# A change to a kernel

A Trainium2 kernel in Tile for eight cores. Each change is traced through the code before it is run; then its result is given, and at the end why.

## The inputs

From the reference program:

~~~python
kernel_name = 'mk_xattn_seq_d1_seqx_r4_0fcf36'
~~~

The reference program's inputs, by name, type and shape, before any split over the cores:

~~~text
x: bfloat16 [16, 256, 512]
ctx_2048: bfloat16 [16, 256, 512]
L0_xattn_Wq: bfloat16 [256, 256]
L0_xattn_Wk: bfloat16 [256, 256]
L0_xattn_Wv: bfloat16 [256, 256]
L0_xattn_Wo: bfloat16 [256, 256]
L0_xattn_ln_q_g: bfloat16 [256]
L0_xattn_ln_q_b: bfloat16 [256]
L0_xattn_ln_kv_g: bfloat16 [256]
L0_xattn_ln_kv_b: bfloat16 [256]
L0_xattn_ffn_ln_g: bfloat16 [256]
L0_xattn_ffn_ln_b: bfloat16 [256]
L0_xattn_W1: bfloat16 [256, 512]
L0_xattn_b1: bfloat16 [512]
L0_xattn_W2: bfloat16 [512, 256]
L0_xattn_b2: bfloat16 [256]
~~~

## The kernel

This version passes the check below. Lines that stand in the diff are not repeated here, as marked.

~~~python
import math
import numpy as np
import ml_dtypes
import concourse.bass as bass
import concourse.tile as tile
from concourse import mybir
from concourse.libnrt import get_dma_mask_from_physical, logical_to_physical_core_id
BF = mybir.dt.bfloat16
F32 = mybir.dt.float32
I32 = mybir.dt.int32
ALU = mybir.AluOpType
ACT = mybir.ActivationFunctionType
AX = mybir.AxisListType
ET = mybir.EngineType
C, T, H, DH, NB = 256, 512, 16, 16, 2
EPS = 1e-5
SAFE_QK2 = 57600.0
def input_shard_spec():
    ax = ("core_a", "core_b", "hbm")
    return {"x": (ax, None, None), "ctx_2048": (ax, None, None)}
def _consts():
    pos = np.arange(T, dtype=np.float64)[:, None]
    div = np.exp(np.arange(0, C, 2, dtype=np.float64) * (-math.log(10000.0) / C))
    ang = pos * div
    pe = np.zeros((T, C))
    pe[:, 0::2] = np.sin(ang)
    pe[:, 1::2] = np.cos(ang)
    pe = pe.T.reshape(2, 128, T).transpose(1, 0, 2).reshape(128, 2 * T)
    ident = np.eye(128)
    mean = np.full((128, 128), 1.0 / C)
    ones = np.ones((128, 128))
# ... lines 32 to 76 stand in the diff
        w1 = cst.tile([128, 2, 2 * C], BF, name="w1")
        w2 = cst.tile([128, 4, C], BF, name="w2")
        nc.sync.dma_start(out=wo[:], in_=W["Wo"].rearrange("(k p) c -> p k c", p=128))
# ... lines 80 to 385 stand in the diff
                me = int(arm) % 128
                if rank:
                    cc.remote_dma(
                        land[i][:, rank, :], ob[i][:].rearrange("p k t -> p (k t)"), remote_sem=cc.sems[i],
                        pid=to % 8, routing_id=arm.pa.rid, dma_engine_mask=get_dma_mask_from_physical(me, to),
                    )
                else:
                    cc.wait_entry_barrier(synchronizes=[land[i][:]])
                    tot = 0
                    for r in range(1, 8):
# ... lines 396 to 423 stand in the diff
~~~

## The check

Each version is built for the chip and then run in the instruction-level simulator with its race detector on. The run must end, and the outputs must be finite and agree with the reference within bounds. A version can fail by a data race, a semaphore race, a deadlock, NaN or inf, wrong values, a read of memory that it has not written, or a refusal by the build. The simulator fills memory that was never written with NaN and refuses most reads of bytes that still belong to an earlier tile. Tile gives a tile its slot at its first write; tiles of one tag take their slots in the order in which the code first writes them, while other ready work may be reordered; a deadlock over slots is found when the kernel is built. The race detector takes semaphore waits and drains, with what follows from them, as order. Queue order serves between TensorE's matmuls and transposes, except in the row-tile case below; on another engine it does not order a compute instruction's write after an earlier compute instruction's read, whatever the distance. It also counts as data races, when nothing orders them, two engines on one PSUM bank and 32-partition quadrant, reads included; two matmuls from different row tiles of one tiling mode into one bank and quadrant; and two Pool instructions in which different Q7 cores both read or both write the same 16 partitions, the cores being counted from each operand's start partition. A wait on an engine's compute instruction covers its earlier compute instructions. Most reads of SBUF or PSUM bytes last written under another tensor's name are refused, padding included.

## Change 1, to the kernel above

~~~diff
--- before.py
+++ after.py
@@ -32,45 +32,60 @@
     blk = np.zeros((128, 8))
     blk[np.arange(128), np.arange(128) // 16] = 1.0
     small = np.concatenate([ident, mean, ones, blk], axis=1)
-    return pe.astype(ml_dtypes.bfloat16), small.astype(ml_dtypes.bfloat16)
+    return pe.astype(ml_dtypes.bfloat16), small.astype(ml_dtypes.bfloat16), blk.astype(np.float32)
 def kernel(tc: tile.TileContext, ins: dict, outs: list) -> None:
     nc = tc.nc
     W = {k.replace("L0_xattn_", ""): v for k, v in ins.items()}
     x_d, c_d, out_d = ins["x"], ins["ctx_2048"], outs[0]
-    pe_np, small_np = _consts()
+    pe_np, small_np, mask_np = _consts()
     pe_d, small_d = nc.inline_tensor(pe_np, name="pe_tab"), nc.inline_tensor(small_np, name="small_tab")
+    mask_d = nc.inline_tensor(mask_np, name="mask_tab")
     from contextlib import ExitStack
     with ExitStack() as es:
         pool = lambda name, bufs, **k: es.enter_context(tc.tile_pool(name=name, bufs=bufs, **k))
         cst = pool("cst", 1)
         wk = pool("wk", 2)
-        pp = pool("pp", 8)
+        pp = pool("pp", 10)
         psS = pool("psS", 3, space=bass.MemoryType.PSUM)
         psV = pool("psV", 1, space=bass.MemoryType.PSUM)
         psM = pool("psM", 1, space=bass.MemoryType.PSUM)
-        land = [cst.tile([128, 8, 2 * n], BF, name=f"land{i}") for i, n in enumerate((T, T // 2, T // 2))]
+        pieces = [(0, 0, T), (1, 0, 384), (1, 384, 128)]
+        land = [cst.tile([128, 8, 2 * n], BF, name=f"land{i}") for i, (_, _, n) in enumerate(pieces)]
         cc = es.enter_context(
             tc.collective(replica_groups=[list(range(8))], shared_outs=[l[:] for l in land], sems=3)
         )
-        xr, cr = [], []
-        for b in range(NB):
-            xr.append(cst.tile([128, 2, T], BF, name=f"xr{b}"))
-            cr.append(cst.tile([128, 2, T], BF, name=f"cr{b}"))
+        es.enter_context(tc.manual_schedule(engines={ET.Activation}))
+        mm = nc.tensor.matmul
+        V, G, A = nc.vector, nc.gpsimd, nc.scalar
+        xr = [cst.tile([128, 2, T], BF, name=f"xr{b}") for b in range(NB)]
+        cr = [cst.tile([128, 2, T], BF, name=f"cr{b}") for b in range(NB)]
         pe = cst.tile([128, 2, T], BF, name="pe")
         small = cst.tile([128, 392], BF, name="small")
+        mask = cst.tile([128, 8], F32, name="mask")
+        wqkv = cst.tile([128, 2, 3, C], BF, name="wqkv")
+        vec = {}
         view = lambda d, b: d[b].rearrange("(k p) t -> p k t", p=128)
-        nc.sync.dma_start(out=cr[0][:], in_=view(c_d, 0))
-        nc.sync.dma_start(out=pe[:], in_=pe_d[:].rearrange("p (k t) -> p k t", k=2))
-        nc.sync.dma_start(out=xr[0][:], in_=view(x_d, 0))
-        nc.scalar.dma_start(out=small[:], in_=small_d[:])
-        wqkv = cst.tile([128, 2, 3, C], BF, name="wqkv")
-        for i, n in ((1, "Wk"), (0, "Wq"), (2, "Wv")):
-            nc.scalar.dma_start(out=wqkv[:, :, i, :], in_=W[n].rearrange("(k p) c -> p k c", p=128))
-        vec = {}
-        for n in ("ln_kv_g", "ln_q_g", "ln_q_b", "ln_kv_b", "ffn_ln_g", "ffn_ln_b", "b1", "b2"):
+        ldw = lambda eng, i, n: eng.dma_start(out=wqkv[:, :, i, :], in_=W[n].rearrange("(k p) c -> p k c", p=128))
+        def ldv(n):
             k = 4 if n == "b1" else 2
             vec[n] = cst.tile([128, k], BF, name="v_" + n)
-            nc.gpsimd.dma_start(out=vec[n][:], in_=W[n].rearrange("(k p) -> p k", p=128))
+            G.dma_start(out=vec[n][:], in_=W[n].rearrange("(k p) -> p k", p=128))
+        nc.sync.dma_start(out=xr[0][:], in_=view(x_d, 0))
+        A.dma_start(out=pe[:], in_=pe_d[:].rearrange("p (k t) -> p k t", k=2))
+        nc.sync.dma_start(out=cr[0][:], in_=view(c_d, 0))
+        A.dma_start(out=small[:], in_=small_d[:])
+        ldw(nc.sync, 0, "Wq")
+        ldw(A, 1, "Wk")
+        for n in ("ln_q_g", "ln_kv_g", "ln_q_b"):
+            ldv(n)
+        ldw(nc.sync, 2, "Wv")
+        G.dma_start(out=mask[:], in_=mask_d[:])
+        dum = cst.tile([128, 4], F32, name="dum")
+        neghalf = cst.tile([128, 4], F32, name="neghalf")
+        V.memset(neghalf[:], -0.5)
+        A.activation(dum[:], neghalf[:], ACT.Exp)
+        for n in ("ln_kv_b", "ffn_ln_g", "ffn_ln_b", "b1", "b2"):
+            ldv(n)
         nc.sync.dma_start(out=cr[1][:], in_=view(c_d, 1))
         nc.sync.dma_start(out=xr[1][:], in_=view(x_d, 1))
         wo = cst.tile([128, 2, C], BF, name="wo")
@@ -80,306 +95,366 @@
         nc.sync.dma_start(out=w1[:], in_=W["W1"].rearrange("(k p) c -> p k c", p=128))
         nc.sync.dma_start(out=w2[:], in_=W["W2"].rearrange("(k p) c -> p k c", p=128))
         ident, meanm, ones, blk = (small[:, 0:128], small[:, 128:256], small[:, 256:384], small[:, 384:392])
-        neghalf = cst.tile([128, 4], F32, name="neghalf")
-        nc.gpsimd.memset(neghalf[:], -0.5)
-        QT = [cst.tile([128, 4, T], BF, name=f"QT{b}") for b in range(NB)]
-        KT = [cst.tile([128, 4, T], BF, name=f"KT{b}") for b in range(NB)]
+        QM = [cst.tile([128, H, T], BF, name=f"QM{b}") for b in range(NB)]
+        KA = [[cst.tile([128, T], BF, name=f"KA{b}{e}") for e in range(2)] for b in range(NB)]
+        KB = [[cst.tile([128, T], BF, name=f"KB{b}{e}") for e in range(2)] for b in range(NB)]
         VA = [cst.tile([128, 4, H, 17], BF, name=f"VA{b}") for b in range(NB)]
         for b in range(NB):
-            nc.gpsimd.memset(KT[b][:], 1.0)
-            nc.gpsimd.memset(QT[b][:], 0.0)
-            nc.gpsimd.memset(VA[b][:], 1.0)
-        mm = nc.tensor.matmul
+            for e in range(2):
+                G.memset(KB[b][e][:], 1.0)
+            G.memset(VA[b][:], 1.0)
         def misc(shape, dt=F32, big=False):
             if big:
                 return psS.tile(shape, dt, name="S")
             return psM.tile(shape, dt, name="M")
         wc = cst.tile([128, 2, 3, C], BF, name="wc")
         w1c = cst.tile([128, 2, 2 * C], BF, name="w1c")
-        bias = cst.tile([128, 8], F32, name="bias")
+        bq = cst.tile([128, 2], F32, name="bq")
         b1f = cst.tile([128, 4], F32, name="b1f")
         b2f = cst.tile([128, 2], F32, name="b2f")
         gf = cst.tile([128, 2], F32, name="gf")
         bqf = cst.tile([128, 2], F32, name="bqf")
         bvc = cst.tile([128, 2], BF, name="bvc")
-        def centre(dst, src, g, n, big):
+        def centre(dst, src, g, n, ps):
             wg = wk.tile([128, 2, n], BF, name="wg", tag=f"wg{n}")
             for k in range(2):
-                nc.vector.tensor_scalar(wg[:, k, :], src[:, k], g[:, k : k + 1], None, ALU.mult)
-            ps = misc([128, n], big=big)
-            for k in range(2):
-                mm(ps[:], meanm, wg[:, k, :], start=k == 0, stop=k == 1)
-            for k in range(2):
-                nc.vector.tensor_tensor(dst[:, k], wg[:, k, :], ps[:], ALU.subtract)
-        def prep_qkv():
-            for i, g in ((1, "ln_kv_g"), (0, "ln_q_g"), (2, "ln_kv_g")):
-                centre(wc[:, :, i, :], wqkv[:, :, i, :], vec[g], C, True)
-            ps = misc([128, 2, 2], big=True)
-            for hh in range(2):
+                V.tensor_scalar(wg[:, k, :], src[:, k], g[:, k : k + 1], None, ALU.mult)
+            for k in range(2):
+                mm(ps, meanm, wg[:, k, :], start=k == 0, stop=k == 1)
+            for k in range(2):
+                V.tensor_tensor(dst[:, k], wg[:, k, :], ps, ALU.subtract)
+        def matvec(ps, w, v, n):
+            for m in range(n):
                 for k in range(2):
-                    mm(ps[:, 0, hh : hh + 1], wqkv[:, k, 0, hh * 128 : hh * 128 + 128], vec["ln_q_b"][:, k : k + 1],
-                       start=k == 0, stop=k == 1)
-            nc.vector.tensor_copy(bias[:, 0:2], ps[:, 0, :])
+                    mm(ps[:, m : m + 1], w[:, k, m * 128 : m * 128 + 128], v[:, k : k + 1], start=k == 0, stop=k == 1)
         def prep_rest():
-            centre(w1c, w1, vec["ffn_ln_g"], 2 * C, False)
+            ps = misc([128, T])
+            centre(w1c, w1, vec["ffn_ln_g"], 2 * C, ps[:])
             yield
             ps = misc([128, 8])
-            for hh in range(2):
-                for k in range(2):
-                    mm(ps[:, hh : hh + 1], wqkv[:, k, 2, hh * 128 : hh * 128 + 128], vec["ln_kv_b"][:, k : k + 1],
-                       start=k == 0, stop=k == 1)
-            for m in range(4):
-                for k in range(2):
-                    mm(ps[:, 2 + m : 3 + m], w1[:, k, m * 128 : m * 128 + 128], vec["ffn_ln_b"][:, k : k + 1],
-                       start=k == 0, stop=k == 1)
-            nc.vector.tensor_copy(bvc[:], ps[:, 0:2])
-            nc.vector.tensor_tensor(b1f[:], ps[:, 2:6], vec["b1"][:], ALU.add)
-            nc.vector.tensor_copy(b2f[:], vec["b2"][:])
+            matvec(ps[:, 0:2], wqkv[:, :, 2, :], vec["ln_kv_b"], 2)
+            matvec(ps[:, 2:6], w1, vec["ffn_ln_b"], 4)
+            V.tensor_copy(bvc[:], ps[:, 0:2])
+            V.tensor_tensor(b1f[:], ps[:, 2:6], vec["b1"][:], ALU.add)
+            V.tensor_copy(b2f[:], vec["b2"][:])
             yield
             ps = misc([128, 2])
-            for hh in range(2):
-                for k in range(2):
-                    mm(ps[:, hh : hh + 1], wo[:, k, hh * 128 : hh * 128 + 128], bvc[:, k : k + 1], start=k == 0, stop=k == 1)
-            nc.vector.tensor_copy(gf[:], vec["ln_q_g"][:])
-            nc.vector.tensor_tensor(bqf[:], ps[:], vec["ln_q_b"][:], ALU.add)
-            yield
-        def stats(xp, n, big, sq_eng):
-            sq = wk.tile([128, 2, T], BF, name="sq")
-            if sq_eng == "act":
-                nc.scalar.activation(sq[:, :, :n], xp, ACT.Square)
-            elif sq_eng == "dve":
-                nc.vector.tensor_tensor(sq[:, :, :n], xp, xp, ALU.mult)
-            else:
-                nc.gpsimd.tensor_tensor(sq[:, :, :n], xp, xp, ALU.mult)
-            nt = n // 128
-            ps = misc([128, 2, 4], big=big)
+            matvec(ps, wo, bvc, 2)
+            V.tensor_copy(gf[:], vec["ln_q_g"][:])
+            V.tensor_tensor(bqf[:], ps[:], vec["ln_q_b"][:], ALU.add)
+            yield
+        def stat_mm(ps, xp, sq, n):
             for i, src in enumerate((xp, sq)):
-                for t in range(nt):
+                for t in range(n // 128):
                     for k in range(2):
                         mm(ps[:, i, t : t + 1], src[:, k, t * 128 : t * 128 + 128], meanm[:, 0:1], start=k == 0, stop=k == 1)
-            st = wk.tile([128, 2, 4], F32, name="st")
-            nc.vector.tensor_copy(st[:, :, :nt], ps[:, :, :nt])
+        def rstd(ps, n):
+            nt = n // 128
+            st = wk.tile([128, 2, 4], F32, name="st", bufs=4)
+            V.tensor_copy(st[:, :, :nt], ps[:, :, :nt])
             nm2 = wk.tile([128, 4], F32, name="nm2")
-            nc.vector.scalar_tensor_tensor(nm2[:, :nt], st[:, 0, :nt], -1.0, st[:, 0, :nt], ALU.mult, ALU.mult)
+            V.scalar_tensor_tensor(nm2[:, :nt], st[:, 0, :nt], -1.0, st[:, 0, :nt], ALU.mult, ALU.mult)
             ve = wk.tile([128, 4], F32, name="ve")
-            nc.vector.scalar_tensor_tensor(ve[:, :nt], st[:, 1, :nt], EPS, nm2[:, :nt], ALU.add, ALU.add)
+            V.scalar_tensor_tensor(ve[:, :nt], st[:, 1, :nt], EPS, nm2[:, :nt], ALU.add, ALU.add)
             rs = wk.tile([128, 4], F32, name="rs", bufs=4)
-            nc.gpsimd.tensor_tensor(rs[:, :nt], ve[:, :nt], neghalf[:, :nt], ALU.pow)
+            G.tensor_tensor(rs[:, :nt], ve[:, :nt], neghalf[:, :nt], ALU.pow)
             return st, rs
         def bcast(ps, col, n):
             dg = wk.tile([128, T], BF, name="dg")
             for t in range(n // 128):
-                nc.vector.tensor_scalar(dg[:, t * 128 : t * 128 + 128], ident, col[:, t : t + 1], None, ALU.mult)
+                V.tensor_scalar(dg[:, t * 128 : t * 128 + 128], ident, col[:, t : t + 1], None, ALU.mult)
             mm(ps, ones, dg[:, :n], start=True, stop=True)
-        qn = [cst.tile([128, 2, T], BF, name=f"qn{b}") for b in range(NB)]
-        flag = [cst.tile([1, 1], I32, name=f"flag{b}") for b in range(NB)]
-        sqq = [cst.tile([128, 2, 2, T], BF, name=f"sqq{b}") for b in range(NB)]
-        def repack(dst, src):
-            for g in range(4):
-                lo = 64 * (g % 2)
-                for j in range(4):
-                    nc.sync.dma_start(
-                        out=dst[32 * j : 32 * j + 16, g, :],
-                        in_=src[lo + 16 * j : lo + 16 * j + 16, g // 2, :],
-                    )
-        def pre(b, big):
-            eng = "act" if big else "pool"
-            v = nc.vector if big else nc.gpsimd
-            cp = wk.tile([128, 2, T], BF, name="cp")
-            xp = wk.tile([128, 2, T], BF, name="xp")
-            v.tensor_tensor(cp[:], cr[b][:], pe[:], ALU.add)
-            v.tensor_tensor(xp[:], xr[b][:], pe[:], ALU.add)
-            st, rs = stats(cp, T, big, eng)
-            yield
-            ps = misc([128, T], big=big)
-            bcast(ps[:], rs, T)
-            bck = wk.tile([128, T], BF, name="bck")
-            nc.vector.tensor_copy(bck[:], ps[:])
-            yield
-            kc = wk.tile([128, 2, T], BF, name="kc")
-            for hh in range(2):
-                ps = misc([128, T], big=big)
-                for k in range(2):
-                    mm(ps[:], wc[:, k, 1, hh * 128 : hh * 128 + 128], cp[:, k, :], start=k == 0, stop=k == 1)
-                nc.vector.tensor_tensor(kc[:, hh, :], ps[:], bck[:], ALU.mult)
-                yield
-            repack(KT[b], kc)
-            st, rsx = stats(xp, T, big, eng)
-            yield
-            mr = wk.tile([128, 4], F32, name="mr")
-            nc.vector.tensor_tensor(mr[:], st[:, 0, :], rsx[:], ALU.mult)
-            bcx = wk.tile([128, 2, T], BF, name="bcx")
-            for i, col in enumerate((rsx, mr)):
-                ps = misc([128, T], big=big)
-                bcast(ps[:], col, T)
-                nc.vector.tensor_copy(bcx[:, i, :], ps[:])
-                yield
-            qc = wk.tile([128, 2, T], BF, name="qc")
-            for hh in range(2):
-                ps = misc([128, T], big=big)
-                for k in range(2):
-                    mm(ps[:], wc[:, k, 0, hh * 128 : hh * 128 + 128], xp[:, k, :], start=k == 0, stop=k == 1)
-                qt = wk.tile([128, T], BF, name="qt")
-                nc.vector.tensor_tensor(qt[:], ps[:], bcx[:, 0, :], ALU.mult)
-                nc.vector.tensor_scalar(qc[:, hh, :], qt[:], bias[:, hh : hh + 1], None, ALU.add)
-                yield
-            repack(QT[b], qc)
+        def proj(ps, i, e, src):
+            for k in range(2):
+                mm(ps, wc[:, k, i, e * 128 : e * 128 + 128], src[:, k, :], start=k == 0, stop=k == 1)
+        rq = [cst.tile([128, 2, T], BF, name=f"rq{b}") for b in range(NB)]
+        bcs = [cst.tile([128, 3, T], BF, name=f"bcs{b}") for b in range(NB)]
+        qcs = [cst.tile([128, 2, T], BF, name=f"qc{b}") for b in range(NB)]
+        cp = [cst.tile([128, 2, T], BF, name=f"cp{b}") for b in range(NB)]
+        xp = [cst.tile([128, 2, T], BF, name=f"xp{b}") for b in range(NB)]
+        prod = cst.tile([1, 2], F32, name="prod")
+        flag = cst.tile([1, 1], I32, name="flag")
+        def k_done(b, e):
+            G.tensor_copy(KB[b][e][64:128, :], KA[b][e][64:128, :])
+        def q_heads(b, e, qt, hs):
+            for j in hs:
+                V.tensor_scalar(QM[b][:, 8 * e + j, :], qt, bq[:, e : e + 1], mask[:, j : j + 1], ALU.add, ALU.mult)
+        def q_done(b, e, qt):
+            V.tensor_scalar(qcs[b][:, e, :], qt, bq[:, e : e + 1], None, ALU.add)
+        def job_k(b, e):
+            ps = misc([128, T])
+            proj(ps[:], 1, e, cp[b])
+            V.tensor_tensor(KA[b][e][:], ps[:], bcs[b][:, 0, :], ALU.mult)
+            k_done(b, e)
+            yield
+        def job_q(b, e):
+            ps = misc([128, T])
+            proj(ps[:], 0, e, xp[b])
+            qt = wk.tile([128, T], BF, name="qt")
+            V.tensor_tensor(qt[:], ps[:], bcs[b][:, 1, :], ALU.mult)
+            q_heads(b, e, qt[:], range(4))
+            yield
+            q_heads(b, e, qt[:], range(4, 8))
+            q_done(b, e, qt[:])
+            yield
+        def job_v(b, rs):
             for tt in range(2):
-                ps = misc([128, 2, C], big=big)
+                ps = misc([128, 2, C])
                 for t in range(2):
                     kt = tt * 2 + t
                     for k in range(2):
-                        mm(ps[:, t, :], cp[:, k, kt * 128 : kt * 128 + 128], wc[:, k, 2, :], start=k == 0, stop=k == 1)
+                        mm(ps[:, t, :], cp[b][:, k, kt * 128 : kt * 128 + 128], wc[:, k, 2, :], start=k == 0, stop=k == 1)
                 for t in range(2):
                     kt = tt * 2 + t
-                    nc.vector.tensor_scalar(
+                    V.tensor_scalar(
                         VA[b][:, kt, :, 0:16], ps[:, t, :].rearrange("p (h d) -> p h d", h=H), rs[:, kt : kt + 1], None, ALU.mult
                     )
                 yield
-            for k in range(2):
-                v.tensor_tensor(qn[b][:, k, :], xp[:, k, :], bcx[:, 0, :], ALU.mult)
-                v.tensor_tensor(qn[b][:, k, :], qn[b][:, k, :], bcx[:, 1, :], ALU.subtract)
-            nc.gpsimd.tensor_tensor(sqq[b][:, 0], qc[:], qc[:], ALU.mult)
-            nc.gpsimd.tensor_tensor(sqq[b][:, 1], kc[:], kc[:], ALU.mult)
-            ps = misc([128, 2, 4, 2, 8], big=big)
+        def job_mr(b, st, rsx):
+            mr = wk.tile([128, 4], F32, name="mr")
+            V.tensor_tensor(mr[:], st[:, 0, :], rsx[:], ALU.mult)
+            ps = misc([128, T])
+            bcast(ps[:], mr, T)
+            V.tensor_copy(bcs[b][:, 2, :], ps[:])
+            yield
+        def job_res(b):
+            for k in range(2):
+                G.tensor_tensor(rq[b][:, k, :], xp[b][:, k, :], bcs[b][:, 1, :], ALU.mult)
+                G.tensor_tensor(rq[b][:, k, :], rq[b][:, k, :], bcs[b][:, 2, :], ALU.subtract)
+                V.tensor_scalar(rq[b][:, k, :], rq[b][:, k, :], gf[:, k : k + 1], bqf[:, k : k + 1], ALU.mult, ALU.add)
+            yield
+        def job_check(b):
+            sqq = wk.tile([128, 2, 2, T], BF, name="sqq", bufs=1)
+            G.tensor_tensor(sqq[:, 0], qcs[b][:], qcs[b][:], ALU.mult)
+            for e in range(2):
+                G.tensor_tensor(sqq[:, 1, e], KA[b][e][:], KA[b][e][:], ALU.mult)
+            yield
+            ps = misc([128, 2, 4, 2, 8])
             for i in range(2):
                 for t in range(4):
-                    for hh in range(2):
-                        mm(ps[:, i, t, hh, :], sqq[b][:, i, hh, t * 128 : t * 128 + 128], blk, start=True, stop=True)
+                    for e in range(2):
+                        mm(ps[:, i, t, e, :], sqq[:, i, e, t * 128 : t * 128 + 128], blk, start=True, stop=True)
             mx = wk.tile([128, 2], BF, name="mx")
-            nc.vector.tensor_reduce(mx[:], ps[:].rearrange("p i t h e -> p i (t h e)"), AX.X, ALU.max)
-            yield
-            ps = misc([1, 2, 128], big=big)
+            V.tensor_reduce(mx[:], ps[:].rearrange("p i t h e -> p i (t h e)"), AX.X, ALU.max)
+            yield
+            ps = misc([1, 2, 128])
             for i in range(2):
                 mm(ps[:, i, :], mx[:, i : i + 1], ident, start=True, stop=True)
             m2 = wk.tile([1, 2], F32, name="m2")
-            nc.vector.tensor_reduce(m2[:], ps[:], AX.X, ALU.max)
-            pr = wk.tile([1, 1], F32, name="pr")
-            nc.vector.tensor_tensor(pr[:], m2[:, 0:1], m2[:, 1:2], ALU.mult)
-            nc.vector.tensor_scalar(flag[b][:], pr[:], SAFE_QK2, None, ALU.is_gt)
-            yield
-        def guard(b):
-            val = nc.values_load(flag[b][0:1, 0:1], engines=[ET.PE, ET.DVE], min_val=0, max_val=1,
-                                 skip_runtime_bounds_check_because="a comparison writes 0 or 1")
-            with tc.If(val != 0):
-                for g in range(4):
-                    mt = wk.tile([128, 4, 4, 32], BF, name="mt")
-                    nc.vector.memset(mt[:], 0.0)
-                    for t in range(4):
-                        for j in range(4):
-                            ps = psS.tile([128, T], F32, name="S")
-                            mm(ps[:], QT[b][32 * j : 32 * j + 16, g, t * 128 : t * 128 + 128], KT[b][32 * j : 32 * j + 16, g, :],
-                               start=True, stop=True)
-                            nc.vector.tensor_reduce(mt[:, t, j, 16:17], ps[:], AX.X, ALU.max, negate=True)
-                    ps = psS.tile([128, T], F32, name="S")
-                    for t in range(4):
-                        mm(ps[:, t * 128 : t * 128 + 128], mt[:, t].rearrange("p j e -> p (j e)"), ident, start=True, stop=True)
-                    nc.vector.tensor_tensor(QT[b][:, g, :], QT[b][:, g, :], ps[:], ALU.add)
-        ctxs = {}
-        def attention(b, q0, nq, jobs, out_ctx):
-            kpb = T // nq
-            quads = [(g, kk) for g in range(4) for kk in range(4 // kpb)]
-            ntq = nq // 128
-            St, Pt, pv = {}, {}, {}
-            def qk(i):
-                g, kk = quads[i]
-                for u in range(2):
-                    S = psS.tile([128, 2, T], F32, name="S")
-                    St[i, u] = S
-                    for jj in range(2):
-                        j = 2 * u + jj
-                        for m in range(kpb):
-                            kt = kk * kpb + m
-                            mm(S[:, jj, m * nq : m * nq + nq], KT[b][32 * j : 32 * j + 17, g, kt * 128 : kt * 128 + 128],
-                               QT[b][32 * j : 32 * j + 17, g, q0 : q0 + nq], start=True, stop=True)
-            def ex(i):
-                for u in range(2):
-                    P = pp.tile([128, 2, T], BF, name="P")
-                    Pt[i, u] = P
-                    nc.scalar.activation(P[:], St.pop((i, u))[:], ACT.Exp, scale=0.25)
-            def pvm(i):
-                g, kk = quads[i]
-                if kk == 0:
-                    pv[g] = psV.tile([128, ntq, 4, 17], F32, name="pv")
-                first = kk == 0
-                for u in range(2):
-                    P = Pt.pop((i, u))
-                    for jj in range(2):
-                        for m in range(kpb):
-                            kt = kk * kpb + m
-                            for t in range(ntq):
-                                j = 2 * u + jj
-                                mm(pv[g][:, t, j, :], P[:, jj, m * nq + t * 128 : m * nq + t * 128 + 128], VA[b][:, kt, 4 * g + j, :],
-                                   start=first, stop=kt == 3, skip_group_check=True)
-                                first = False
-                if kk == 4 // kpb - 1:
+            V.tensor_reduce(m2[:], ps[:], AX.X, ALU.max)
+            V.tensor_tensor(prod[:, b : b + 1], m2[:, 0:1], m2[:, 1:2], ALU.mult)
+            yield
+        def pre0():
+            b = 0
+            wg = wk.tile([128, 2, 2, C], BF, name="wg0", bufs=1)
+            sq = [wk.tile([128, 2, T], BF, name="sq") for _ in range(2)]
+            pa = psS.tile([128, 2, T], F32, name="S")
+            pb = psS.tile([128, 2, T], F32, name="S")
+            pc = psS.tile([128, 2, T], F32, name="S")
+            pst = psM.tile([128, 2, 2, 4], F32, name="M")
+            sts = []
+            for k in range(2):
+                V.tensor_tensor(xp[b][:, k], xr[b][:, k], pe[:, k], ALU.add)
+                A.activation(sq[0][:, k], xp[b][:, k], ACT.Square)
+            stat_mm(pst[:, 0], xp[b], sq[0], T)
+            for k in range(2):
+                V.tensor_tensor(cp[b][:, k], cr[b][:, k], pe[:, k], ALU.add)
+                A.activation(sq[1][:, k], cp[b][:, k], ACT.Square)
+            stx, rsx = rstd(pst[:, 0], T)
+            pst2 = psV.tile([128, 2, 4], F32, name="pv")
+            stat_mm(pst2, cp[b], sq[1], T)
+            for i, g in ((0, "ln_q_g"), (1, "ln_kv_g")):
+                for k in range(2):
+                    V.tensor_scalar(wg[:, k, i, :], wqkv[:, k, i, :], vec[g][:, k : k + 1], None, ALU.mult)
+                for k in range(2):
+                    mm(pa[:, i, 0:C], meanm, wg[:, k, i, :], start=k == 0, stop=k == 1)
+                for k in range(2):
+                    V.tensor_tensor(wc[:, k, i, :], wg[:, k, i, :], pa[:, i, 0:C], ALU.subtract)
+            stc, rsc = rstd(pst2, T)
+            proj(pb[:, 0, :], 0, 0, xp[b])
+            proj(pb[:, 1, :], 1, 0, cp[b])
+            qraw = wk.tile([128, T], BF, name="qraw", bufs=1)
+            kraw = wk.tile([128, T], BF, name="kraw", bufs=1)
+            A.copy(qraw[:], pb[:, 0, :])
+            A.copy(kraw[:], pb[:, 1, :])
+            ps = psM.tile([128, 2], F32, name="M")
+            matvec(ps, wqkv[:, :, 0, :], vec["ln_q_b"], 2)
+            V.tensor_copy(bq[:], ps[:])
+            bcast(pc[:, 0, :], rsx, T)
+            bcast(pc[:, 1, :], rsc, T)
+            qt = wk.tile([128, T], BF, name="qt")
+            V.tensor_tensor(qt[:], qraw[:], pc[:, 0, :], ALU.mult)
+            q_heads(b, 0, qt[:], range(0, 2))
+            V.tensor_tensor(KA[b][0][:], kraw[:], pc[:, 1, :], ALU.mult)
+            k_done(b, 0)
+            A.copy(bcs[b][:, 1, :], pc[:, 0, :])
+            A.copy(bcs[b][:, 0, :], pc[:, 1, :])
+            def rest():
+                ps = misc([128, T])
+                centre(wc[:, :, 2, :], wqkv[:, :, 2, :], vec["ln_kv_g"], C, ps[:, 0:C])
+                yield from job_v(b, rsc)
+                q_heads(b, 0, qt[:], range(2, 8))
+                q_done(b, 0, qt[:])
+                yield
+                yield from job_k(b, 1)
+                yield from job_q(b, 1)
+                yield from prep_rest()
+                yield from job_mr(b, stx, rsx)
+                yield from job_res(b)
+                yield from job_check(b)
+            return rest()
+        def pre1():
+            b = 1
+            G.tensor_tensor(cp[b][:], cr[b][:], pe[:], ALU.add)
+            G.tensor_tensor(xp[b][:], xr[b][:], pe[:], ALU.add)
+            res = []
+            for src in (cp[b], xp[b]):
+                sq = wk.tile([128, 2, T], BF, name="sq")
+                G.tensor_tensor(sq[:], src[:], src[:], ALU.mult)
+                ps = misc([128, 2, 4])
+                stat_mm(ps, src, sq, T)
+                res.append(rstd(ps, T))
+                yield
+            (stc, rsc), (stx, rsx) = res
+            for i, col in enumerate((rsc, rsx)):
+                ps = misc([128, T])
+                bcast(ps[:], col, T)
+                V.tensor_copy(bcs[b][:, i, :], ps[:])
+                yield
+            for e in range(2):
+                yield from job_k(b, e)
+                yield from job_q(b, e)
+            yield from job_v(b, rsc)
+            yield from job_mr(b, stx, rsx)
+            yield from job_res(b)
+            yield from job_check(b)
+            mxp = wk.tile([1, 1], F32, name="mxp")
+            V.tensor_reduce(mxp[:], prod[:], AX.X, ALU.max)
+            V.tensor_scalar(flag[:], mxp[:], SAFE_QK2, None, ALU.is_gt)
+        def ksel(b, h):
+            return (KA if h % 8 < 4 else KB)[b][h // 8]
+        def fill(b):
+            for e in range(2):
+                V.memset(KA[b][e][64:65, :], 1.0)
+            for h in range(H):
+                row = 64 if h % 8 < 4 else 0
+                mt = wk.tile([128, 4, 128], BF, name="mt", bufs=1)
+                V.memset(mt[:], 0.0)
+                for t in range(4):
+                    ps = psM.tile([128, T], F32, name="M")
+                    mm(ps[:], QM[b][:, h, t * 128 : t * 128 + 128], ksel(b, h)[:], start=True, stop=True)
+                    V.tensor_reduce(mt[:, t, row : row + 1], ps[:], AX.X, ALU.max, negate=True)
+                ps = psM.tile([128, T], F32, name="M")
+                for t in range(4):
+                    mm(ps[:, t * 128 : t * 128 + 128], mt[:, t], ident, start=True, stop=True)
+                V.tensor_tensor(QM[b][:, h, :], QM[b][:, h, :], ps[:], ALU.add)
+        ctx = [cst.tile([128, n // 128, C], BF, name=f"ctx{i}") for i, (_, _, n) in enumerate(pieces)]
+        class Unit:
+            def __init__(self, piece, pair, kk):
+                self.b, self.q0, self.nq = pieces[piece]
+                self.piece, self.pair, self.kk = piece, pair, kk
+                self.kpb = T // self.nq if self.nq in (128, 256) else 1
+                self.ctx = ctx[piece]
+            def tiles(self):
+                for jj in range(2):
+                    for m in range(self.kpb):
+                        yield jj, 2 * self.pair + jj, self.kk * self.kpb + m, m * self.nq
+            def qk(self, S=None):
+                self.S = S if S is not None else psS.tile([128, 2, T], F32, name="S")
+                for jj, h, kt, o in self.tiles():
+                    mm(self.S[:, jj, o : o + self.nq], ksel(self.b, h)[:, kt * 128 : kt * 128 + 128],
+                       QM[self.b][:, h, self.q0 : self.q0 + self.nq], start=True, stop=True)
+            def ex(self):
+                n = self.nq * self.kpb
+                self.P = pp.tile([128, 2, T], BF, name="P")
+                A.activation(self.P[:, :, :n], self.S[:, :, :n], ACT.Exp, scale=0.25)
+            def pvm(self, state):
+                ntq = self.nq // 128
+                g = self.pair // 2
+                first = self.pair % 2 == 0 and self.kk == 0
+                if first:
+                    state["pv"] = psV.tile([128, ntq, 4, 17], F32, name="pv")
+                pv = state["pv"]
+                for jj, h, kt, o in self.tiles():
+                    for t in range(ntq):
+                        mm(pv[:, t, h % 4, :], self.P[:, jj, o + t * 128 : o + t * 128 + 128], VA[self.b][:, kt, h, :],
+                           start=first, stop=kt == 3, skip_group_check=True)
+                        first = False
+                if self.pair % 2 == 1 and self.kk == 4 // self.kpb - 1:
                     rc = wk.tile([128, 4, 4], F32, name="rc")
-                    nc.vector.reciprocal(rc[:, :ntq], pv[g][:, :, :, 16])
-                    for t in range(ntq):
-                        nc.vector.tensor_tensor(
-                            out_ctx[:, t, 64 * g : 64 * g + 64].rearrange("p (j d) -> p j d", j=4),
-                            pv[g][:, t, :, 0:16],
-                            rc[:, t, :].unsqueeze(2).to_broadcast([128, 4, 16]),
-                            ALU.mult,
-                        )
-            n = len(quads)
-            qk(0)
-            for i in range(n):
-                ex(i)
-                if i + 1 < n:
-                    qk(i + 1)
-                if i >= 1:
-                    pvm(i - 1)
-                next(jobs, None)
-            pvm(n - 1)
-        def post(b, q0, nq, ctx, ob, big, gelu_gate=None):
-            ntq = nq // 128
-            sqe = "dve" if big else "pool"
-            tp = misc([128, 2, T], BF, big=big)
+                    V.reciprocal(rc[:, :ntq], pv[:, :, :, 16])
+                    V.tensor_tensor(
+                        self.ctx[:, :, 64 * g : 64 * g + 64].rearrange("p t (j d) -> p t j d", j=4),
+                        pv[:, :, :, 0:16],
+                        rc[:, :ntq].unsqueeze(3).to_broadcast([128, ntq, 4, 16]),
+                        ALU.mult,
+                    )
+        def units(piece):
+            nq = pieces[piece][2]
+            kpb = T // nq if nq in (128, 256) else 1
+            return [Unit(piece, p, kk) for p in range(8) for kk in range(4 // kpb)]
+        ob = [cst.tile([128, 2, n], BF, name=f"ob{i}") for i, (_, _, n) in enumerate(pieces)]
+        hs = [cst.tile([128, 4, n], BF, name=f"hs{i}") for i, (_, _, n) in enumerate(pieces)]
+        hp = {}
+        rr = [cst.tile([128, 2, n], BF, name=f"rr{i}") for i, (_, _, n) in enumerate(pieces)]
+        def post_a(i, tail=False):
+            b, q0, n = pieces[i]
+            ntq = n // 128
+            tp = misc([128, 2, T], BF, big=tail)
             for t in range(ntq):
                 for k in range(2):
-                    nc.tensor.transpose(tp[:, k, t * 128 : t * 128 + 128], ctx[:, t, k * 128 : k * 128 + 128], ident)
-            cT = wk.tile([128, 2, T], BF, name="cT")
-            nc.vector.tensor_copy(cT[:, :, :nq], tp[:, :, :nq])
-            yield
-            rq = wk.tile([128, 2, T], BF, name="rq")
-            r = wk.tile([128, 2, T], BF, name="r")
-            for k in range(2):
-                nc.vector.tensor_scalar(rq[:, k, :nq], qn[b][:, k, q0 : q0 + nq], gf[:, k : k + 1], bqf[:, k : k + 1], ALU.mult, ALU.add)
+                    nc.tensor.transpose(tp[:, k, t * 128 : t * 128 + 128], ctx[i][:, t, k * 128 : k * 128 + 128], ident)
+            cT = wk.tile([128, 2, T], BF, name="cT", bufs=1)
+            V.tensor_copy(cT[:, :, :n], tp[:, :, :n])
+            yield
+            r = rr[i]
+            sq = wk.tile([128, 2, T], BF, name="sq")
             for m in range(2):
-                ps = misc([128, T], big=big)
+                ps = misc([128, T], big=tail)
                 for k in range(2):
-                    mm(ps[:, :nq], wo[:, k, m * 128 : m * 128 + 128], cT[:, k, :nq], start=k == 0, stop=k == 1)
-                nc.vector.tensor_tensor(r[:, m, :nq], ps[:, :nq], rq[:, m, :nq], ALU.add)
-                yield
-            st, rs = stats(r[:, :, :nq], nq, big, sqe)
-            yield
-            ps = misc([128, T], big=big)
-            bcast(ps[:, :nq], rs, nq)
+                    mm(ps[:, :n], wo[:, k, m * 128 : m * 128 + 128], cT[:, k, :n], start=k == 0, stop=k == 1)
+                V.tensor_tensor(r[:, m, :], ps[:, :n], rq[b][:, m, q0 : q0 + n], ALU.add)
+                if tail:
+                    V.tensor_tensor(sq[:, m, :n], r[:, m, :], r[:, m, :], ALU.mult)
+                else:
+                    G.tensor_tensor(sq[:, m, :n], r[:, m, :], r[:, m, :], ALU.mult)
+                yield
+            ps = misc([128, 2, 4], big=tail)
+            stat_mm(ps, r, sq, n)
+            st, rs = rstd(ps, n)
+            yield
+            ps = misc([128, T], big=tail)
+            bcast(ps[:, :n], rs, n)
+            rz = wk.tile([128, 2, T], BF, name="rz", bufs=1)
             bc = wk.tile([128, T], BF, name="bcr")
-            nc.vector.tensor_copy(bc[:, :nq], ps[:, :nq])
-            rz = wk.tile([128, 2, T], BF, name="rz")
-            for k in range(2):
-                nc.vector.tensor_tensor(rz[:, k, :nq], r[:, k, :nq], bc[:, :nq], ALU.mult)
-            yield
-            h = wk.tile([128, 4, T], BF, name="h")
+            V.tensor_copy(bc[:, :n], ps[:, :n])
+            for k in range(2):
+                V.tensor_tensor(rz[:, k, :n], r[:, k, :], bc[:, :n], ALU.mult)
+            yield rz
+        def w1_mm(ps, rz, m, n):
+            for k in range(2):
+                mm(ps, w1c[:, k, m * 128 : m * 128 + 128], rz[:, k, :n], start=k == 0, stop=k == 1)
+        def post_w1(i, rz):
+            n = pieces[i][2]
+            hp[i] = wk.tile([128, 4, n], F32, name="hp", tag="hp", bufs=1, padded_shape=[128, 4, T])
             for m in range(4):
-                ps = misc([128, T], big=big)
-                for k in range(2):
-                    mm(ps[:, :nq], w1c[:, k, m * 128 : m * 128 + 128], rz[:, k, :nq], start=k == 0, stop=k == 1)
-                nc.scalar.activation(h[:, m, :nq], ps[:, :nq], ACT.Gelu, bias=b1f[:, m : m + 1])
-                yield
+                ps = misc([128, T])
+                w1_mm(ps[:, :n], rz, m, n)
+                V.tensor_scalar(hp[i][:, m, :], ps[:, :n], b1f[:, m : m + 1], None, ALU.add)
+                yield
+        def gelu(i):
+            A.activation(hs[i][:], hp[i][:], ACT.Gelu)
+        def post_w2(i, tail=False):
+            n = pieces[i][2]
             for m in range(2):
-                ps = misc([128, T], big=big)
+                ps = misc([128, T], big=tail)
                 for k in range(4):
-                    mm(ps[:, :nq], w2[:, k, m * 128 : m * 128 + 128], h[:, k, :nq], start=k == 0, stop=k == 3)
-                nc.vector.scalar_tensor_tensor(ob[:, m, :], ps[:, :nq], b2f[:, m : m + 1], r[:, m, :nq], ALU.add, ALU.add)
-                yield
-        pieces = [(0, 0, T), (1, 0, T // 2), (1, T // 2, T // 2)]
-        ob = [cst.tile([128, 2, n], BF, name=f"ob{i}") for i, (_, _, n) in enumerate(pieces)]
+                    mm(ps[:, :n], w2[:, k, m * 128 : m * 128 + 128], hs[i][:, k, :], start=k == 0, stop=k == 3)
+                V.scalar_tensor_tensor(ob[i][:, m, :], ps[:, :n], b2f[:, m : m + 1], rr[i][:, m, :], ALU.add, ALU.add)
+                yield
         def send(i):
             b, q0, n = pieces[i]
-            dst = lambda r: out_d[2 * r + b].rearrange("(k p) t -> p k t", p=128)[:, :, q0 : q0 + n]
+            dst = lambda k: out_d[:, k * 128 : k * 128 + 128, q0 : q0 + n].rearrange("(r b) p t -> b p r t", b=2)[b]
             for arm in tc.SwitchCoreId([ET.Pool, ET.SP], n=128):
                 rank = arm.logical % 8
                 to = logical_to_physical_core_id(arm.logical - rank, arm.node_id_4)
@@ -396,28 +471,98 @@
                         src = logical_to_physical_core_id(arm.logical + r, arm.node_id_4)
                         tot += bin(get_dma_mask_from_physical(src, to)).count("1")
                     cc.wait_inc(cc.sems[i], tot, acquire=[land[i][:]])
-                    nc.sync.dma_start(out=dst(0), in_=ob[i][:])
-                    for r in range(1, 8):
-                        nc.sync.dma_start(out=dst(r), in_=land[i][:, r, :].rearrange("p (k t) -> p k t", k=2))
-        def chain(*gens):
-            for g in gens:
-                yield from g
+                    for k in range(2):
+                        nc.sync.dma_start(out=dst(k)[:, 0], in_=ob[i][:, k, :])
+                        nc.sync.dma_start(out=dst(k)[:, 1:8], in_=land[i][:, 1:8, k * n : k * n + n])
         def run(g):
-            for _ in g:
+            last = None
+            for last in g:
                 pass
-        ctx = [cst.tile([128, n // 128, C], BF, name=f"ctx{i}") for i, (_, _, n) in enumerate(pieces)]
-        prep_qkv()
-        run(pre(0, True))
-        guard(0)
-        j0 = chain(prep_rest(), pre(1, False))
-        attention(0, 0, T, j0, ctx[0])
-        run(j0)
-        guard(1)
-        j1 = post(0, 0, T, ctx[0], ob[0], False)
-        attention(1, 0, T // 2, j1, ctx[1])
-        j2 = chain(j1, post(1, 0, T // 2, ctx[1], ob[1], False))
-        attention(1, T // 2, T // 2, j2, ctx[2])
-        run(j2)
-        run(post(1, T // 2, T // 2, ctx[2], ob[2], True))
-        for i in range(3):
-            send(i)
+            return last
+        from collections import deque
+        jobs = deque()
+        def step():
+            while jobs:
+                try:
+                    next(jobs[0])
+                    return
+                except StopIteration:
+                    jobs.popleft()
+        def post0():
+            rz = None
+            for rz in post_a(0):
+                if rz is None:
+                    yield
+            yield from post_w1(0, rz)
+            yield
+            yield
+            gelu(0)
+            yield from post_w2(0)
+            send(0)
+        def post1():
+            rz = None
+            for rz in post_a(1):
+                if rz is None:
+                    yield
+            yield from post_w1(1, rz)
+        U = units(0) + units(1) + units(2)
+        n0, n1 = len(units(0)), len(units(0)) + len(units(1))
+        jobs.append(pre0())
+        U[0].qk()
+        U[1].qk()
+        jobs.append(pre1())
+        state = {}
+        done = 0
+        for i, u in enumerate(U):
+            u.ex()
+            if i + 2 < len(U):
+                U[i + 2].qk()
+            step()
+            lag = 4 if i < 8 else 1
+            if i + 1 in (n0, n1):
+                lag = 0
+            while done <= i - lag:
+                U[done].pvm(state)
+                done += 1
+            if i + 1 == n0:
+                while jobs:
+                    step()
+                val = nc.values_load(flag[0:1, 0:1], engines=[ET.PE, ET.DVE, ET.Activation], min_val=0, max_val=1,
+                                     skip_runtime_bounds_check_because="a comparison writes 0 or 1")
+                with tc.If(val != 0):
+                    fill(0)
+                    st2 = {}
+                    for w in units(0):
+                        w.qk()
+                        w.ex()
+                        w.pvm(st2)
+                    fill(1)
+                    for w in U[n0 : n0 + 2]:
+                        w.qk(w.S)
+                jobs.append(post0())
+            if i + 1 == n1:
+                while jobs:
+                    step()
+                jobs.append(post1())
+        while done < len(U):
+            U[done].pvm(state)
+            done += 1
+        while jobs:
+            step()
+        gelu(1)
+        ga = post_a(2, True)
+        next(ga)
+        next(ga)
+        g2 = post_w2(1, True)
+        next(g2)
+        next(ga)
+        next(ga)
+        next(g2)
+        rz = next(ga)
+        send(1)
+        ps = psS.tile([128, 4, 128], F32, name="S")
+        for m in range(4):
+            w1_mm(ps[:, m, :], rz, m, 128)
+            A.activation(hs[2][:, m, :], ps[:, m, :], ACT.Gelu, bias=b1f[:, m : m + 1])
+        run(post_w2(2, True))
+        send(2)
~~~

### Trace

1. Hunks in order.
- `_consts` also returns `blk` as float32; `mask` becomes an F32 [128,8] tile. `pp` goes to 10 slots, pieces become 512/384/128 columns, and `land` is sized to match. Activation is put under `manual_schedule`. Loads are spread over three queues.
- `QT`/`KT` with their memsets are replaced by `QM` [128,16,512] and `KA`/`KB` [128,512]. `KB` and `VA` get a memset.
- `centre`, `matvec`, `prep_rest`, `stat_mm`, `rstd` and `bcast` are reshaped. `pre` becomes `pre0` plus `rest()`, `pre1` and `job_*`.
- `guard` becomes `fill` plus one `tc.If` after unit 31. `attention` becomes `Unit` with `ex`, `qk` and `pvm`.
- `post` is split into `post_a`, `post_w1`, `gelu` and `post_w2`. `send` uses one DMA per k for the seven remote ranks. The driver is a loop with `jobs` and `step()`.

2. PSUM space. `psS` holds [128,2,512] F32, which is 2 banks per slot, times 3 = 6. `psV` takes one bank and `psM` one. The sum is 8, so it fits. `psM.tile([128, 2, 2, 4])` and the BF `tp` [128,2,512] each fit 2 KiB.

3. SBUF space, roughly per partition. `land` 32 KiB, `QM` 32, `KA`/`KB` 8, inputs 8, `cp`/`xp` 8, `rq`/`bcs`/`qcs` 14, weights and their centred copies about 13, `VA` 4.3, `ctx`/`ob`/`rr`/`hs` 20, `pe`/`small` 3: about 142. `pp` adds 20 and `wk` about 36, of which `hp` is 8. Near 198 against about 208 usable, so no refusal shows.

4. Does the head mask give right scores? `q_heads` writes `QM[b][:, 8 * e + j, :]` as (qt + bq) times `mask[:, j]`, nonzero only on partitions 16j to 16j+15. For j<4 the stationary operand is `KA`, otherwise `KB`, whose rows 64 to 127 are copied from `KA` and whose rows 0 to 63 are ones. Rows where QM is zero contribute nothing. In `fill`, row 64 (KA) or row 0 (KB) carries the negative maximum against a one. The arithmetic holds. The two pointer scalars `bq` and `mask` are both F32, so they have the same dtype, as VectorE requires (the Trainium skill, "VectorE: DVE Perf Modes").

5. Slots at the start. `pa`, `pb`, `pc` take the three S slots. `U[0].qk()` needs `pa` back after its V subtract, `U[1]` needs `pb` after the two `A.copy`, and `U[2]` needs `pc` after the V multiplies and the `bcs` copies. All of these Activation copies stand in code before `ex` of unit 0, so the fixed Activation order makes no cycle here. In steady state `U[i+2]` takes the slot that `ex` of `U[i-1]` released.

6. Who writes each `QM` head before its first `qk`? `QM` has no memset: the removed `nc.gpsimd.memset(QT[b][:], 0.0)` has no successor. For batch 0, `pre0` runs `q_heads(b, 0, qt[:], range(0, 2))`, so heads 0 and 1 are written. Heads 2 to 7 are left to `rest()`: `q_heads(b, 0, qt[:], range(2, 8))`.

`pre0` has no yield of its own, so `pre0()` runs at once and returns the generator `rest()`. That generator is the head of `jobs`.

7. Unit order. `units(0)` has nq = 512. 512 is not in (128, 256), so kpb = 1 and the list is `[Unit(piece, p, kk) for p in range(8) for kk in range(4)]`. U[0] to U[3] are pair 0, heads 0 and 1; U[4] is pair 1, kk 0, heads 2 and 3 (`2 * self.pair + jj`).

8. Driver by hand; each trip runs `u.ex()`, then `U[i + 2].qk()`, then `step()`.
- Before the loop: U[0].qk, U[1].qk, heads 0 and 1, written.
- i=0: U[2].qk, heads 0 and 1. The step runs `centre` for V, enters `job_v` and stops at the yield after tt=0.
- i=1: U[3].qk, heads 0 and 1. The step does tt=1 and yields.
- i=2: U[4].qk, heads 2 and 3. Only afterwards does the step leave `job_v` and reach `q_heads(b, 0, qt[:], range(2, 8))`.

So the matmuls with `QM[0][:, 2, 0:512]` and `QM[0][:, 3, 0:512]` as moving operand stand in the code before the first write of those columns.

9. Could something else close it? Could the scheduler move the V write ahead? Dependencies are taken from the order in which accesses are traced: a read traced first makes the later write wait for it (WAR), so this fixes the wrong order rather than mending it. Could the bytes hold something valid? `QM0` is a bufs=1 tile in `cst`, first written through heads 0 and 1, which gives the whole tile its slot; heads 2 and 3 have had no writer at that point. `fill` writes only under the flag and much later. Nothing closes it.

10. Scale of the effect. Each step does one yield, so the write falls exactly one trip late: U[5] at i=3 and later see proper heads 2 and 3. U[4] alone reads unwritten bytes, over kt = 0 for both heads. Its exp goes into P, `pvm` adds it to `pv`, and every query's sum in heads 2 and 3 is touched. Unwritten memory is NaN, so a missed read would spread as NaN.

11. Remaining places. `KB[0][0]` for heads 4 to 7 is copied by `k_done(b, 0)` in `pre0`, before U[8]. Heads 8 and up are written at steps 4 and 5, with U[16].qk at i=14: in time. `VA` of batch 0 is complete after step 1, and `pvm` of unit 0 comes at i=4: in time. At i=30 and 31, U[32].qk and U[33].qk read `QM[1]` heads 0 and 1. `rest` takes 16 yields, so `pre1` starts near i=16 and yields four times before `job_k(1, 0)`; its first `job_q` falls near i=21: in time.

12. Weighing. The tensor that lost its memset is read one step ahead of its writer on every schedule, because the order is fixed in code. No build refusal or slot cycle was found earlier. The forecast is a failure at U[4]'s score matmul reading never-written `QM0` bytes; if only its values are noticed, the symptom would be NaN in the scores.

Verdict before the run: it reads memory that it has not written, or goes out of bounds (chance of passing: 4 in 100).

### Result

The version read memory that it had not written, or went out of bounds.

~~~text
concourse.bass_interp.WorkerFailure: Worker process crashed during simulation: 1 (exit code 1), 2 (exit code 1), 3 (exit code 1), 4 (exit code 1), 5 (exit code 1), 6 (exit code 1), 7 (exit code 1), 8 (exit code 1)
Worker 1 raised RuntimeError: Attempt to read data for sbuf tensor QM0_164 (id: 30) accessed memory that's uninitialized
(The other workers' errors are in this exception's `raised`, and on stderr.)
~~~

## Trying a fix

Step 8 found this fault: worker 1's `QM0_164` is `QM[0]`, and `U[4].qk()` at i=2 reads heads 2 and 3 before `rest()` writes them. The repair must put both writes ahead of that call; `pre0` already has `qt`, so its range can grow to four heads.

~~~diff
--- before.py
+++ after.py
@@ -285,5 +285,5 @@
             qt = wk.tile([128, T], BF, name="qt")
             V.tensor_tensor(qt[:], qraw[:], pc[:, 0, :], ALU.mult)
-            q_heads(b, 0, qt[:], range(0, 2))
+            q_heads(b, 0, qt[:], range(0, 4))
             V.tensor_tensor(KA[b][0][:], kraw[:], pc[:, 1, :], ALU.mult)
             k_done(b, 0)
@@ -294,5 +294,5 @@
                 centre(wc[:, :, 2, :], wqkv[:, :, 2, :], vec["ln_kv_g"], C, ps[:, 0:C])
                 yield from job_v(b, rsc)
-                q_heads(b, 0, qt[:], range(2, 8))
+                q_heads(b, 0, qt[:], range(4, 8))
                 q_done(b, 0, qt[:])
                 yield
~~~

Heads 0 to 3 are written before the driver loop. Heads 4 to 7 follow in the step at i=2, before `U[8].qk()` at i=6, and heads 8 up come by i=5. No tile is added. The main risk is a fault hidden so far: `k_done` starts its Pool operands at partition 64, so other Q7 cores serve those partitions than in full-height Pool instructions, and an unordered pair would be a race. The early `send(0)` is a smaller risk. Chance of passing: 66 in 100.

The patched version passed the check.

The run confirms that writing heads 0 to 3 in `pre0` is enough in the simulator; the patched version was not run on a chip. It reported neither risk of the forecast, the Pool operands at partition 64 and the early `send(0)`. The patch cures the fault. It gives up part of the deferral: two mask writes now stand ahead of the `KA[0][0]` write. By the traced order, calling `step()` before `U[i + 2].qk()` would also put the writes ahead of `U[4].qk()`; that variant was not run.

## Why change 1 failed

The deciding rule comes from Tile's tracking of accesses in traced order: a read traced before its writer gets no wait on it, and the later write is held behind the read instead.

Before the change, memsets covered the whole of the `QT` tiles, and `run(pre(0, True))` finished batch 0's repacking before `attention` issued its first score matmul.

A chip would be harmed too (not run): the matmul would use whatever bytes the SBUF held, and the result enters the softmax sums of the two heads.

The trace in hindsight. The forecast was right. Step 8 decided it, and step 9 rightly ruled out reordering.

Step 11 is false in its count: "`rest` takes 16 yields" should be 14 (`job_v` 2, the bare yield 1, `job_k` 1, `job_q` 2, `prep_rest` 3, `job_mr` 1, `job_res` 1, `job_check` 3). Hence "near i=16" is i=14, and the first `job_q` "near i=21" is i=19. Its conclusion stands, since `U[32].qk()` comes at i=30.

The first result settles that the build raised no refusal and no slot deadlock, and the patched version passed with the rest of the change in place.

To carry over. When a whole-tile preparation is cut into generator steps interleaved with look-ahead matmuls, with or without a memset of the tile (a memset would only turn the unwritten read into a read of wrong values), tabulate for each slice the trip of its first write against the trip of its first read, counting every yield and whether the read is issued before the step.
